# A change to a kernel

A Trainium2 kernel in raw Bass. Each change is traced through the code before it is run; then its result is given, and at the end why.

## The inputs

From the reference program:

~~~python
kernel_name = 'mk_cond_resid_d4_seqx_r4_29bfe0'
~~~

The reference program's inputs, by name, type and shape:

~~~text
x: float32 [64, 64, 256]
cond_1024: float32 [64, 256]
L0_cond_Wq: float32 [256, 256]
L0_cond_bq: float32 [256]
L0_cond_Wk_is: float32 [256, 256]
L0_cond_bk_is: float32 [256]
L0_cond_Wv_is: float32 [256, 256]
L0_cond_bv_is: float32 [256]
L0_cond_Wg: float32 [256, 1024]
L0_cond_bg: float32 [1024]
L0_cond_Wk_cs: float32 [256, 256]
L0_cond_bk_cs: float32 [256]
L0_cond_Wv_cs: float32 [256, 256]
L0_cond_bv_cs: float32 [256]
L0_cond_Wo_is: float32 [256, 256]
L0_cond_bo_is: float32 [256]
L0_cond_Wo_cs: float32 [256, 256]
L0_cond_bo_cs: float32 [256]
L0_cond_Wgate: float32 [512, 256]
L0_cond_bgate: float32 [256]
L0_cond_W1: float32 [256, 1024]
L0_cond_b1: float32 [1024]
L0_cond_W2: float32 [1024, 256]
L0_cond_b2: float32 [256]
L0_cond_ln1_g: float32 [256]
L0_cond_ln1_b: float32 [256]
L0_cond_ln2_g: float32 [256]
L0_cond_ln2_b: float32 [256]
L0_cond_Wout: float32 [256, 256]
L0_cond_bout: float32 [256]
L1_cond_Wx: float32 [256, 256]
L1_cond_Wh: float32 [256, 256]
L1_cond_b: float32 [256]
L2_cond_Wx: float32 [256, 1024]
L2_cond_Wh: float32 [256, 1024]
L2_cond_b: float32 [1024]
L3_cond_conv_b: float32 [256]
L3_cond_Wp: float32 [256, 128]
L3_cond_bp: float32 [128]
L3_cond_Ws: float32 [256, 64]
L3_cond_bs: float32 [64]
L3_cond_A_log: float32 [64]
L3_cond_dt_log: float32 [64]
L3_cond_Wo: float32 [64, 256]
L3_cond_bo: float32 [256]
~~~

## The kernel

This version passes the check below. Parts that the changes do not touch are left out, as marked.

~~~python
from contextlib import ExitStack
import concourse.bass as bass
from concourse import mybir
ALU = mybir.AluOpType
ACT = mybir.ActivationFunctionType
AX = mybir.AxisListType
F32 = mybir.dt.float32
BF16 = mybir.dt.bfloat16
P = 128
B, T, D = 64, 64, 256
H, DH, NK = 16, 16, 4
KT = D // P
HG = P // DH
CB = 8
CN = CB * T
NCH = B // CB
PAIRS = CB // 2
FF = 4 * D
FT = FF // P
# ... lines 20 to 23 left out
def cond_resid_kernel(nc, a, out):
    ctx = ExitStack()
    with ctx:
        def sem(name):
            return ctx.enter_context(nc.semaphore(name))
        arena = ctx.enter_context(nc.sbuf_tensor("arena", [P, 52800], F32))
        psum = ctx.enter_context(nc.psum_tensor("psum", [P, 8, 512], F32))
        taken = [0]
        def carve(*dims):
            n = 1
            for d in dims:
                n *= d
            v = arena[:, taken[0]:taken[0] + n]
            taken[0] += n
            assert taken[0] <= 52800, taken[0]
            names = "abcd"[:len(dims)]
            if len(dims) == 1:
                return v
            return v.rearrange(f"p ({' '.join(names)}) -> p {' '.join(names)}",
                               **{n: d for n, d in zip(names, dims)})
        ident = carve(P)
        xT_all = carve(KT, T, B)
        phase_start = taken[0]
        overlay = phase_start + (T + B) * D
        wq, wk, wv = carve(KT, D), carve(KT, D), carve(KT, D)
        w_is = carve(KT, 2 * D)
        w_cs = carve(KT, 2 * D)
        w1 = carve(KT, FF)
        w2 = carve(FT, D)
        wout = carve(KT, D)
        cols = carve(40)
# ... lines 55 to 73 stand in the diff
        lnb = carve(PAIRS, D)
        x1_res = carve(PAIRS, D)
        ffT = carve(KT, CN)
        hT = carve(FT, CN)
        xres = carve(KT, CN)
# ... lines 79 to 83 left out
        zT, qT, kT = carve(KT, CN), carve(KT, CN), carve(KT, CN)
        k_bd = carve(KT, HG, CN)
        x2T = hT[:, 4:4 + KT, :]
        wog_is = hT[:, 0:2, 0:D]
        wog_cs = hT[:, 0:2, D:2 * D]
        wgate = hT[:, 2:4, :].rearrange("p a b -> p (a b)").rearrange("p (k n) -> p k n", k=4)
        wg = hT[:, 4:8, :].rearrange("p a b -> p (a b)").rearrange("p (k n) -> p k n", k=KT)
# ... lines 91 to 102 stand in the diff
        NCOLS = 2 * (len(COLS0) - 1) + FT
        bgc = proj3[:, 0, 0:8]
# ... lines 105 to 107 left out
        s_ps = psum[:, 0:2, :]
        pT_ps = psum[:, 0:2, :].rearrange("p a (b n) -> p (a b) n", n=P)
# ... lines 110 to 117 stand in the diff
        ld_first = sem("ld_first")
        ld_cond = sem("ld_cond")
        ld_gate = sem("ld_gate")
# ... lines 121 to 129 stand in the diff
        gt_done = sem("gt_done")
        kcs_ps = sem("kcs_ps")
        kcs_done = sem("kcs_done")
        vcs_ps = sem("vcs_ps")
        vcs_done = sem("vcs_done")
        cst_ps = sem("cst_ps")
        cst_done = sem("cst_done")
        row_ps = sem("row_ps")
        row_done = sem("row_done")
# ... lines 139 to 145 left out
        pv_ps = sem("pv_ps")
        a_ps = sem("a_ps")
# ... lines 148 to 170 left out
        cspt_done = sem("cspt_done")
        ctx_done = sem("ctx_done")
# ... lines 173 to 181 left out
        gelu_done = sem("gelu_done")
        y_done = sem("y_done")
# ... lines 184 to 190 stand in the diff
        rstd1 = sem("rstd1")
        xh1 = sem("xh1")
# ... lines 193 to 201 left out
        def diag_rows(h):
            return slice(h * DH, (h + 1) * DH)
        kp = "(k p) n -> p k n"
        loads = []
        loads.append((wq, a["L0_cond_Wq"].rearrange(kp, p=P)))
        loads.append((wk, a["L0_cond_Wk_is"].rearrange(kp, p=P)))
        loads.append((wv, a["L0_cond_Wv_is"].rearrange(kp, p=P)))
        loads.append((zT, a["xT"].rearrange(kp, p=P)[:, :, 0:CN]))
        loads.append((cols[:, 0:NCOLS], a["cols0"]))
        first_loads, loads = loads, []
        loads.append((condT, a["condT"].rearrange(kp, p=P)))
        loads.append((wg, a["L0_cond_Wg"].rearrange(kp, p=P)))
        loads.append((bgc, a["bg_cols"]))
        loads.append((wvcs, a["L0_cond_Wv_cs"].rearrange(kp, p=P)))
        loads.append((wkcs, a["L0_cond_Wk_cs"].rearrange(kp, p=P)))
# ... lines 217 to 223 stand in the diff
        loads.append((wog_is, a["Wo_isT"].rearrange(kp, p=P)))
        loads.append((wog_cs, a["Wo_csT"].rearrange(kp, p=P)))
        loads.append((wgate, a["L0_cond_Wgate"].rearrange(kp, p=P)))
        gate_loads, loads = loads, []
        loads.append((w1, a["L0_cond_W1"].rearrange(kp, p=P)))
        loads.append((w2, a["L0_cond_W2"].rearrange(kp, p=P)))
        loads.append((wout, a["L0_cond_Wout"].rearrange(kp, p=P)))
        loads.append((ln1_g_row, a["L0_cond_ln1_g"].partition_broadcast(P)))
        loads.append((x1_b_row, a["L0_cond_ln1_b"].partition_broadcast(P)))
        loads.append((x1_res[:, 0, :], a["L0_cond_b2"].partition_broadcast(P)))
        loads.append((bias3[:, 2 * D:3 * D], a["L0_cond_bgate"].partition_broadcast(P)))
        LD_W = 16 * len(loads)
# ... lines 236 to 340 left out
        def sp_tail(sp):
            def load(landed, dst, src):
                sp.dma_start(dst, src).then_inc(landed, 16)
            sp.wait_ge(pv_ps, PAIRS * NCH)
# ... lines 345 to 358 left out
            sp.wait_ge(xout_done, KT * NCH)
# ... lines 360 to 362 left out
            def store(t):
                sp.wait_ge(x3n_done, t + 1)
                apart(sp)
                sp.dma_start(x3_dram[bass.ds(t - 1, 2)].rearrange("o b n -> (o b) n"), x3n).then_inc(st_x3, 16)
                for r in range(2):
                    sp.dma_start(x3r_dram[bass.ds(T - t - r, 1)].rearrange("o b n -> (o b) n"),
                                 x3n[B * r:B * (r + 1)]).then_inc(st_x3r, 16)
# ... lines 370 to 372 left out
            sp.wait_ge(st_x3r, 16 * LATE)
# ... lines 374 to 376 left out
            sp.wait_ge(st_x3, 8 * T)
            sp.wait_ge(st_x3r, 16 * T)
            load(ld_x3r, x3r[0:T - LATE], x3r_dram[0:T - LATE])
            sp.wait_ge(conv_ps, 16)
# ... lines 381 to 386 left out
            for g in range(8):
                sp.wait_ge(o_done, 2 * (g + 1))
                sp.dma_start(out_tiles[:, tiles(g), :], x3t[:, 4 * g:4 * g + 4, :]
                             ).then_inc(st_out, 16)
            sp.wait_ge(st_out, 16 * 8)
        def pe_tail(pe):
            mm = pe.matmul
# ... lines 394 to 525 left out
        def dve_tail(dve):
            tt = dve.tensor_tensor
            def cell(t):
# ... lines 529 to 531 left out
                tt(fc, ifo[:, 1, :], cc, ALU.mult).then_inc(fc_done, 1)
                dve.wait_ge(g_done, t + 1)
                tt(ig, ifo[:, 0, :], gg, ALU.mult).then_inc(ig_done, 1)
                dve.wait_ge(fc_done, t + 1)
                dve.wait_ge(ig_done, t + 1)
                tt(cc, fc, ig, ALU.add).then_inc(c_done, 1)
# ... lines 538 to 542 left out
            def layer1_out(t, r):
# ... lines 544 to 546 left out
                tt(x2s[r], h1T_ps, x1s[r], ALU.add).then_inc(x2_done, 1)
            def hidden(t, r):
                dve.wait_ge(tc_done, t + 1)
                dve.wait_ge(h2t_ps, t)
                tt(h2n, ifo[:, 2, :], tc, ALU.mult).then_inc(h2_done, 1)
# ... lines 552 to 558 left out
                tt(x3s[r], hT_ps, x2s[r], ALU.add).then_inc(x3_done, 1)
# ... lines 560 to 577 left out
            dve.scalar_tensor_tensor(out=cols3[:, 9:11], in0=cols3[:, 3:5], scalar=0.0, in1=cols3[:, 7:9],
                                     op0=ALU.max, op1=ALU.add).then_inc(col3, 1)
            dve.wait_ge(col3, 2)
            tt(cols3[:, 11:12], cols3[:, 9:10], cols3[:, 10:11], ALU.mult).then_inc(col3, 1)
# ... lines 582 to 590 left out
            dve.tensor_scalar(dd, dd, cols3[:, 12:13], None, ALU.mult).then_inc(col3, 1)
# ... lines 592 to 595 left out
            def softplus(j):
                r = j % 2
                dve.wait_ge(ln_done, j + 1)
                dve.scalar_tensor_tensor(out=bt[:, r, :], in0=bt[:, r, :], scalar=0.0, in1=soft[:, r, :], op0=ALU.max,
                                         op1=ALU.add).then_inc(sp_done, 1)
            def drive(j):
                dve.wait_ge(sp_done, j + 1)
                dve.scalar_tensor_tensor(out=u[:, j, :], in0=u[:, j, :], scalar=cols3[:, 10:11], in1=bt[:, j % 2, :],
                                         op0=ALU.mult, op1=ALU.mult).then_inc(v_done, 1)
# ... lines 605 to 610 left out
            def read_out(j):
# ... lines 612 to 614 left out
                tt(y3[:, j % 2, :], st3[:, j % 2, :], ct[:, j % 2, :], ALU.mult).then_inc(yy_done, 1)
            def out_add(m):
                dve.wait_ge(xb_done, m // 4 + 1)
                dve.wait_ge(yo_ps, m + 1)
                rows = x3t[:, 2 * m:2 * m + 2, :].rearrange("p a n -> p (a n)")
                tt(rows, psum[:, 2 + m % 4, :], rows, ALU.add).then_inc(o_done, 1)
            def copy_conv(j, g):
# ... lines 622 to 625 left out
                for k in range(KT):
                    dve.tensor_scalar(
                        cvT[g // 2][:, k, g % 2 * 256:(g % 2 + 1) * 256].rearrange("p (b t) -> p b t", t=T),
                        conv_t[:, :, k, :], cols3[:, 5 + k:6 + k], None, ALU.add).then_inc(cvt_done, 1)
# ... lines 630 to 660 left out
        def act_tail(act):
            ac = act.activation
            def gates(t, r):
# ... lines 664 to 666 left out
                ac(ifo, a2[:, 0:3], ACT.Sigmoid).then_inc(ifo_done, 1)
                ac(gg, a2[:, 3], ACT.Tanh).then_inc(g_done, 1)
            def layer1(t, r):
                act.wait_ge(a1_ps, t + 1)
                act.wait_ge(h1t_ps, t)
                ac(h1n, psum[:, r, 0:P], ACT.Tanh).then_inc(h1_done, 1)
            def cell_tanh(t):
                act.wait_ge(c_done, t + 1)
                ac(tc, cc, ACT.Tanh).then_inc(tc_done, 1)
            def rows(t):
# ... lines 677 to 679 left out
                ac(x3n, psum[:, 6, 0:D], ACT.Copy).then_inc(x3n_done, 2)
# ... lines 681 to 692 left out
            def log_part(dst, src, n0):
                ac(dst, src, ACT.Abs).then_inc(abs_done, 1)
                act.wait_ge(abs_done, n0 + 1)
                ac(dst, dst, ACT.Exp, scale=-1.0).then_inc(ex_done, 1)
# ... lines 697 to 704 left out
            for j in range(4):
# ... lines 706 to 711 left out
                ac(ct[:, r, :], psum[:, 7, :], ACT.Tanh, bias=cols3[:, 2:3]).then_inc(ct_done, 1)
        def pool_tail(pool):
# ... lines 714 to 735 left out
            for q in range(4):
                pool.wait_ge(ld_x3t, 16 * 17)
                pool.tensor_tensor(x3t[:, 8 * q:8 * q + 8, :], x3t[:, 8 * q:8 * q + 8, :],
                                   bo_row.unsqueeze(1).broadcast_to([P, 8, D]), ALU.add
# ... lines 740 to 750 left out
        def _(sp):
            def load(landed, dst, src):
                sp.dma_start(dst, src).then_inc(landed, 16)
            def load_zt(n):
# ... lines 755 to 767 stand in the diff
                sp.wait_ge(kt_done, KT * (c + 1))
                apart(sp)
                sp.wait_ge(scores_ps, PAIRS * c)
                for h in range(HG):
                    sp.dma_start(k_bd[diag_rows(h), :, h, :], kT[diag_rows(h)]).then_inc(ld_kbd, 16)
            for dst, dram in first_loads:
                load(ld_first, dst, dram)
            for dst, dram in cond_loads:
                load(ld_cond, dst, dram)
# ... lines 777 to 789 stand in the diff
                if q is not None:
                    sp.wait_ge(iz_done, PAIRS * q)
                    apart(sp)
                    load(ld_zn, z_nat, a["x_nat"].rearrange("(c i p) n -> c p i n", i=PAIRS, p=P)[q])
# ... lines 794 to 802 stand in the diff
        @block.tensor
        def _(pe):
            mm = pe.matmul
            def condition():
                for jk in range(NK * KT):
                    for k in range(KT):
                        x = mm(psum[:, 6, jk * B:(jk + 1) * B], wg[:, k, jk * P:(jk + 1) * P], condT[:, k, :],
                               start=k == 0, stop=k == 1)
                x.then_inc(gt_ps, 1)
# ... lines 812 to 820 stand in the diff
                    for k in range(KT):
                        x = mm(psum[:, 7, g * 256:(g + 1) * 256], wkcs[:, k, g * P:(g + 1) * P], gtT[:, :, k, :],
                               start=k == 0, stop=k == 1)
# ... lines 824 to 830 stand in the diff
                            x = mm(psum[:, 4 + i, m * D:(m + 1) * D], wt[:, k, m * P:(m + 1) * P], wgate[:, g0 + k, :],
                                   start=k == 0, stop=k == 1)
                x.then_inc(gm_ps, 1)
                for i, (w, b) in enumerate(((w_is, "bv_is"), (w_cs, "bv_cs"))):
                    for m in range(KT):
                        for k in range(KT):
# ... lines 837 to 845 stand in the diff
                        x = mm(psum[:, 7, i * D + k * P:i * D + (k + 1) * P], c_[:, k:k + 1].broadcast_to([P, P]),
                               ident, start=True, stop=True)
                for i, c_ in enumerate((c_is, c_cs)):
                    for k in range(KT):
                        x = mm(psum[:, 6, D:2 * D], c_[:, k:k + 1].broadcast_to([P, P]), wgate[:, 2 * i + k, :],
                               start=i + k == 0, stop=i + k == 2)
                x.then_inc(row_ps, 1)
                pe.wait_ge(pe_w, 2)
            def keys(n, q):
                pe.wait_ge(ld_zt, 16 * n)
                if q is not None:
                    pe.wait_ge(y_done, PAIRS * q + 2)
                else:
                    pe.wait_ge(v0_done, 4 * n)
                    pe.wait_ge(v1_done, 4 * n)
                for g in range(KT):
                    for k in range(KT):
                        x = mm(psum[:, 4 + g, :], wk[:, k, g * P:(g + 1) * P], zT[:, k, :], start=k == 0, stop=k == 1)
                    x.then_inc(kq_ps, 1)
            def queries(n, q):
                if q is not None:
                    pe.wait_ge(y_done, PAIRS * (q + 1))
                else:
                    pe.wait_ge(qt_done, KT * n)
                for g in range(KT):
                    for k in range(KT):
                        x = mm(psum[:, 6 + g, :], wq[:, k, g * P:(g + 1) * P], zT[:, k, :], start=k == 0, stop=k == 1)
                    x.then_inc(kq_ps, 1)
            def values(n):
                for i in range(2):
                    pe.wait_ge(kt_done, KT * n + i + 1)
                    for b in range(2):
                        for k in range(KT):
                            x = mm(psum[:, 4 + i, b * D:(b + 1) * D], zT[:, k, (2 * i + b) * P:(2 * i + b + 1) * P],
                                   wv[:, k, :], start=k == 0, stop=k == 1)
                    x.then_inc(v_ps, 1)
            def scores(c, p):
                if p == 0:
                    pe.wait_ge(qt_done, KT * (c + 1))
                    pe.wait_ge(ld_kbd, 16 * HG * (c + 1))
# ... lines 886 to 888 left out
                pe.wait_ge(cspt_done, 2 * (PAIRS * c + p))
                for g in range(KT):
# ... lines 891 to 893 left out
                    for half in range(2):
                        b = 2 * p + half
                        x = mm(s_ps[half * 64:half * 64 + 64, g, :], qT[:, g, b * T:(b + 1) * T],
                               k_bd[:, g, :, b * T:(b + 1) * T], start=False, stop=True)
                for g in range(KT):
                    for half in range(2):
                        b = 2 * p + half
                        x = mm(cs_ps[half * 64:half * 64 + 64, g * 32:(g + 1) * 32], qT[:, g, b * T:(b + 1) * T],
                               kcs_bd[:, g, :, b * NK:(b + 1) * NK], start=True, stop=True)
                x.then_inc(scores_ps, 1)
            def transposes(c, p):
# ... lines 905 to 908 left out
                pe.wait_ge(cspt_done, 2 * (PAIRS * c + p))
                apart(pe)
                pe.transpose(cspT_ps, cs_e.rearrange("p a b -> p (a b)"), ident).then_inc(pt_ps, 1)
            def pv(c, p):
# ... lines 913 to 935 stand in the diff
                    pe.wait_ge(x2t_done, KT * q)
# ... lines 937 to 939 left out
                bank = 4 + 2 * (i % 2)
# ... lines 941 to 952 stand in the diff
                    for i in range(PAIRS):
                        if k == 0:
                            pe.wait_ge(normalised, PAIRS * q + i + 1)
                        x = pe.transpose(psum[:, bank + k, i * P:(i + 1) * P], lnb[:, i, k * P:(k + 1) * P], ident)
                    x.then_inc(turned, 1)
            def ff_up(q, i):
# ... lines 959 to 965 left out
                for k in range(KT):
                    x = mm(psum[:, 4 + i % 4, :], w1[:, k, i * P:(i + 1) * P], ffT[:, k, :], start=k == 0, stop=k == 1)
                x.then_inc(ff_ps, 1)
            def ff_down(q, i):
                for k in range(FT):
# ... lines 971 to 976 left out
                    x = mm(psum[:, 4 + i, 0:D], hT[:, k, i * P:(i + 1) * P], w2[:, k, :], start=k == 0,
                           stop=k == FT - 1)
                x.then_inc(c_ps, 1)
            def out_proj(q, m):
                pe.wait_ge(x2t_done, KT * (q + 1))
                for k in range(KT):
                    x = mm(psum[:, 6 + m, :], wout[:, k, m * P:(m + 1) * P], x2T[:, k, :], start=k == 0, stop=k == 1)
                x.then_inc(wout_ps, 1)
            def step(c, q, n):
                nq = n if n is not None else NCH
                after = n + 1 if n is not None else NCH
                for p in range(PAIRS):
                    if c is not None:
# ... lines 990 to 1003 stand in the diff
                                project(q, i, nq)
# ... lines 1005 to 1022 left out
                    if q is not None:
                        if p == 0:
                            project(q, 3, nq)
                        if p == 1:
# ... lines 1027 to 1036 stand in the diff
                if q is not None:
                    pe.wait_ge(qt_done, KT * after)
                    pe.wait_ge(y_done, PAIRS * (q + 1))
                    turn(q, xh2, x2t_ps, 6)
            def first():
                pe.wait_ge(ld_first, LD_FIRST)
                keys(0, None)
                queries(0, None)
                values(0)
# ... lines 1046 to 1053 left out
        def values_of(i, half, h2):
            src = psum[64 * half:64 * half + 64, 4 + i, :].rearrange("p (b j h e) -> p b j h e", b=2, h=2, e=DH)
            return v_bd[64 * h2:64 * h2 + 64, 4 * i + half:4 * i + 4:2, :, h2, :], src[:, :, :, h2, :]
        def row_stats(dve, q, i, done, st):
            dve.wait_ge(done, PAIRS * q + i + 1)
            dve.bn_stats(bn6[:, i, :], lnb[:, i, :]).then_inc(st, 1)
        def layer_norm(dve, q, ks):
# ... lines 1061 to 1066 left out
            dve.tensor_scalar(ve, mv[:, :, 1], EPS, None, ALU.add).then_inc(ves, 1)
            dve.wait_ge(rs, q + 1)
            for i in range(PAIRS):
                dve.tensor_scalar(lnb[:, i, :], lnb[:, i, :], mv[:, i, 0:1], rstd[:, i:i + 1], ALU.subtract,
                                  ALU.mult).then_inc(xh, 1)
        @block.vector
        def _(dve):
            tt, ts = dve.tensor_tensor, dve.tensor_scalar
            def setup():
                dve.wait_ge(ld_cond, LD_COND)
                dve.tensor_copy(mask_l[:], ident[:, 0:T]).then_inc(mask_done, 1)
                dve.tensor_copy(mask_r[:], mask_f).then_inc(mask_done, 1)
# ... lines 1079 to 1088 stand in the diff
                       psum[:, 7, g * 256:(g + 1) * 256].rearrange("p (j b) -> p j b", b=B),
                       col("bk_cs", g), None, ALU.add).then_inc(kcs_done, 1)
            def gate_weights():
                dve.wait_ge(gm_ps, 1)
                for i, w in enumerate((w_is, w_cs)):
                    dve.tensor_copy(w[:, :, D:2 * D], psum[:, 4 + i, :].rearrange("p (m n) -> p m n", m=KT)
                                    ).then_inc(pe_w, 1)
                dve.wait_ge(cst_ps, 1)
                tt(c_is, psum[:, 6, 0:2], cols[:, COL["bo_is"]:COL["bo_is"] + 2], ALU.add).then_inc(cst_done, 1)
                tt(c_cs, psum[:, 6, 2:4], cols[:, COL["bo_cs"]:COL["bo_cs"] + 2], ALU.add).then_inc(cst_done, 1)
            def bias_rows():
                dve.wait_ge(ld_w, LD_W)
                tt(x1_b_row, x1_b_row, x1_res[:, 0, :], ALU.add).then_inc(half_done, 1)
                dve.wait_ge(row_ps, 1)
# ... lines 1103 to 1109 stand in the diff
                    dve.wait_ge(kq_ps, 4 * n + 3 + g)
                    ts(qT[:, g, :], psum[:, 6 + g, :], col("bq", g), None, ALU.add).then_inc(qt_done, 1)
                dve.wait_ge(pv_ps, PAIRS * n)
                dve.wait_ge(v_ps, 2 * n + 2)
                for half in range(2):
                    for h2 in range(2):
                        dst, src = values_of(1, half, h2)
                        dve.tensor_copy(dst, src).then_inc(v1_done, 1)
            s3 = s_ps.rearrange("p g (h k) -> p (g h) k", k=T)
            e3 = e.rearrange("p (h k) -> p h k", k=T)
            cs3 = cs_ps.rearrange("p (h j) -> p h j", j=NK)
            def maxima(c, p):
                dve.wait_ge(scores_ps, PAIRS * c + p + 1)
                dve.tensor_reduce(nmax, s3, AX.X, ALU.max).then_inc(nmax_done, 1)
                dve.tensor_reduce(csm, cs3, AX.X, ALU.max).then_inc(csmax_done, 1)
            def shift(c, p):
# ... lines 1126 to 1128 left out
                tt(e3, s3, nmax.unsqueeze(2).broadcast_to([P, H, T]), ALU.subtract).then_inc(sub_done, 1)
                dve.wait_ge(csmax_done, u)
                tt(cs_e, cs3, csm.unsqueeze(2).broadcast_to([P, H, NK]), ALU.subtract).then_inc(cssub_done, 1)
            def sums(c, p):
                u = PAIRS * c + p + 1
                dve.wait_ge(exp_done, u)
                dve.tensor_reduce(rsum, e3, AX.X, ALU.add).then_inc(rsum_done, 1)
                dve.wait_ge(csexp_done, u)
                dve.tensor_reduce(css, cs_e, AX.X, ALU.add).then_inc(cssum_done, 1)
# ... lines 1138 to 1140 left out
                tt(e3, e3, rinv.unsqueeze(2).broadcast_to([P, H, T]), ALU.mult).then_inc(p_done, 1)
# ... lines 1142 to 1144 left out
                tt(cs_e, cs_e, css.unsqueeze(2).broadcast_to([P, H, NK]), ALU.mult).then_inc(csp_done, 1)
            def copy_pT(c, p):
                dve.wait_ge(pt_ps, PAIRS * c + p + 1)
                dve.wait_ge(pv_ps, PAIRS * c + p)
                dve.tensor_copy(pT[:, 0:4, :], pT_ps[:, 0:4, :]).then_inc(pt0_done, 1)
            def add_bias(q, i):
                dve.wait_ge(a_ps, PAIRS * q + i + 1)
                dve.wait_ge(f_done, count(PAIRS * q + i - 1))
                banks = psum[:, 4 + 2 * (i % 2):6 + 2 * (i % 2), :].rearrange("p a n -> p (a n)")
                tt(proj3[:, i % 2], banks[:, 0:3 * D], bias3, ALU.add).then_inc(abias_done, 1)
            def fuse(q, i):
# ... lines 1156 to 1159 left out
                dve.scalar_tensor_tensor(out=x3[:, 1], in0=x3[:, 2], scalar=1.0, in1=x3[:, 1], op0=ALU.add,
                                         op1=ALU.mult).then_inc(gm_done, 1)
# ... lines 1162 to 1165 left out
                dve.scalar_tensor_tensor(out=lnb[:, i, :], in0=x3[:, 1], scalar=0.5, in1=x3[:, 0], op0=ALU.mult,
                                         op1=ALU.add).then_inc(f_done, 1)
# ... lines 1168 to 1172 left out
            def add_ff(q, i):
# ... lines 1174 to 1177 left out
                tt(lnb[:, i, :], psum[:, 4 + i, 0:D], x1_res[:, i, :], ALU.add).then_inc(y_done, 1)
            def residual(q):
                dve.wait_ge(ld_xr, 16 * (q + 1))
                for m in range(KT):
                    dve.wait_ge(wout_ps, KT * q + m + 1)
                    dve.scalar_tensor_tensor(
# ... lines 1184 to 1186 left out
                        op1=ALU.add).then_inc(xout_done, 1)
            def split_biases():
                dve.wait_ge(ld_bias, 32)
                dve.wait_ge(bones, 3)
                for i in range(3):
# ... lines 1192 to 1194 left out
                    if i < 2:
                        dve.tensor_copy(bpart, brow).then_inc(bpart_done, 1)
                        dve.wait_ge(bpart_done, 2 * i + 2)
                        tt(brow, brow, bpart, ALU.subtract).then_inc(brest_done, 1)
            def step(c, q, n):
                for p in range(PAIRS):
# ... lines 1201 to 1213 left out
                    if c is not None:
                        sums(c, p)
# ... lines 1216 to 1222 stand in the diff
                            fuse(q, 0)
                            add_bias(q, 2)
                        if p == 2:
                            add_ff(q, 0)
                        if p == 3:
                            row_stats(dve, q, 0, y_done, st2)
                            row_stats(dve, q, 1, y_done, st2)
                            add_ff(q, 2)
                            row_stats(dve, q, 2, y_done, st2)
# ... lines 1232 to 1237 stand in the diff
                            fuse(q, 1)
                            add_bias(q, 3)
# ... lines 1240 to 1267 left out
        def _(act):
            ac = act.activation
            def keys(n):
                act.wait_ge(ld_kbd, 16 * HG * n)
                for g in range(KT):
                    act.wait_ge(kq_ps, 4 * n + g + 1)
                    ac(kT[:, g, :], psum[:, 4 + g, :], ACT.Identity, bias=col("bk_is", g)).then_inc(kt_done, 1)
            def values(n):
                act.wait_ge(pv_ps, PAIRS * n)
                act.wait_ge(v_ps, 2 * n + 1)
                for half in range(2):
                    for h2 in range(2):
                        dst, src = values_of(0, half, h2)
                        ac(dst, src, ACT.Copy).then_inc(v0_done, 1)
            def exps(c, p):
                u = PAIRS * c + p + 1
                act.wait_ge(sub_done, u)
                ac(e, e, ACT.Exp, scale=SCALE).then_inc(exp_done, 1)
                act.wait_ge(cssub_done, u)
                ac(cs_e, cs_e, ACT.Exp, scale=SCALE).then_inc(csexp_done, 1)
            def copies(c, p):
                u = PAIRS * c + p + 1
                act.wait_ge(pt_ps, u)
                act.wait_ge(pv_ps, count(u - 1))
                ac(pT[:, 4:8, :], pT_ps[:, 4:8, :], ACT.Copy).then_inc(pt1_done, 1)
                if p == 0 and isinstance(c, int) and c == 0:
# ... lines 1294 to 1305 stand in the diff
                ac(g, g, ACT.Tanh, scale=0.5).then_inc(th_done, 1)
            def gelu(q, i):
# ... lines 1308 to 1313 left out
                ac(hT[:, i, :], psum[:, 4 + i % 4, :], ACT.Gelu, bias=cols[:, c0:c0 + 1]
                   ).then_inc(gelu_done, 1)
            def step(c, q, n):
# ... lines 1317 to 1324 stand in the diff
                            gate(q, 1)
                        if p == 1:
                            for i in range(4):
                                gelu(q, i)
                        if p == 2:
                            for i in range(5, 8):
# ... lines 1331 to 1336 stand in the diff
                            gate(q, 3)
                        if p == 1:
                            gelu(q, 4)
                    if n is not None and q is not None and p == 3:
# ... lines 1341 to 1346 stand in the diff
                act.wait_ge(half_done, 2)
                act.wait_ge(ld_first, LD_FIRST)
                keys(0)
                values(0)
# ... lines 1351 to 1353 left out
        def _(pool):
            tt = pool.tensor_tensor
            def spread_cond(c):
                pool.wait_ge(scores_ps, PAIRS * c)
                for g in range(KT):
# ... lines 1359 to 1368 stand in the diff
                pool.memset(ones, 1.0).then_inc(bones, 1)
# ... lines 1370 to 1379 left out
            def mix(q, i):
# ... lines 1381 to 1383 left out
                tt(x3[:, 1], x3[:, 1], x3[:, 0], ALU.subtract).then_inc(dd_done, 1)
# ... lines 1385 to 1387 left out
                tt(x3[:, 0], x3[:, 0], z_nat[:, i, :], ALU.add).then_inc(iz_done, 1)
            def tail(q, p):
                if p == 0:
# ... lines 1391 to 1393 left out
                    tt(rstd, ve, neg_half, ALU.pow).then_inc(rstd1, 1)
# ... lines 1395 to 1404 left out
                if p == 3:
                    pool.wait_ge(ve2, q + 1)
                    tt(rstd, ve, neg_half, ALU.pow).then_inc(rstd2, 1)
            def first():
                pool.memset(k_bd, 0.0).then_inc(zero_done, 1)
                pool.memset(cs_pT, 0.0).then_inc(zero_done, 1)
# ... lines 1411 to 1454 left out
~~~

## The check

Each version is built for the chip and then run in the instruction-level simulator with its race detector on. The run must end, and the outputs must be finite and agree with the reference within bounds. A version can fail by a data race, a semaphore race, a deadlock, NaN or inf, wrong values, a read of memory that it has not written, or a refusal by the build. The simulator fills memory that was never written with NaN and refuses most reads of bytes that still belong to an earlier tile. The race detector takes semaphore waits and drains, with what follows from them, as order. Queue order serves between TensorE's matmuls and transposes, except in the row-tile case below; on another engine it does not order a compute instruction's write after an earlier compute instruction's read, whatever the distance. It also counts as data races, when nothing orders them, two engines on one PSUM bank and 32-partition quadrant, reads included; two matmuls from different row tiles of one tiling mode into one bank and quadrant; and two Pool instructions in which different Q7 cores both read or both write the same 16 partitions, the cores being counted from each operand's start partition. A wait on an engine's compute instruction covers its earlier compute instructions. Most reads of SBUF or PSUM bytes last written under another tensor's name are refused, padding included.

## Change 1, to the kernel above

~~~diff
--- before.py
+++ after.py
@@ -55,19 +55,17 @@
         bias3 = carve(3 * D)
         ln1_g_row, x1_b_row = carve(D), carve(D)
         hmask = carve(HG)
-        vmask = carve(D)
+        par = carve(2)
         neg_half = carve(PAIRS)
         kcsT = carve(KT, B, NK)
         kcs_bd = carve(KT, HG, CB * NK)
-        vcs_rep = carve(PAIRS, D)
-        vcs_bd = carve(PAIRS, D)
+        vw = carve(PAIRS, 2 * D)
         v_bd = carve(CB, H // 2, 2, DH)
         e = carve(2 * 512)
         pT = carve(2 * PAIRS, P)
-        contexts = carve(2 * KT, CN)
-        ctxT, csxT = contexts[:, 0:KT], contexts[:, KT:2 * KT]
+        ctxT = carve(KT, CN)
         cs_e = carve(H, NK)
-        cs_pT = carve(P)
+        cs_pT = carve(PAIRS, P)
         stats = carve(5 * H)
         proj3 = carve(2, 3 * D)
         z_nat = carve(PAIRS, D)
@@ -91,12 +89,13 @@
         wkcs, wvcs = (xres[:, k, :].rearrange("p (k n) -> p k n", k=KT) for k in range(2))
         condT = z_nat[:, 0, 0:KT * B].rearrange("p (k n) -> p k n", k=KT)
         gtT = z_nat[:, 1:3, :].rearrange("p a b -> p (a b)").rearrange("p (j k b) -> p j k b", j=NK, k=KT)
-        vcs_nat = lnb[0:B]
+        vcsT = lnb.rearrange("p a b -> p (a b)").rearrange("p (h g m n) -> p h g m n", h=2, g=KT, m=2)
+        vw_stage = hT.rearrange("p (s r) n -> p s r n", s=2)
         mask_f = x1_res[:, 1, 0:T]
         c_is, c_cs = cols[:, 32:34], cols[:, 34:36]
         mask_l = ctx.enter_context(nc.sbuf_tensor("mask_l", [P, T], BF16))
         mask_r = ctx.enter_context(nc.sbuf_tensor("mask_r", [P, T], BF16))
-        vcs_dram = nc.dram_tensor("vcs_dram", (NK, B, D), F32, kind="Internal").ap()
+        vw_dram = nc.dram_tensor("vw_dram", (H * NK, B, 2 * D), F32, kind="Internal").ap()
         x3_dram = nc.dram_tensor("x3_dram", (T, B, D), F32, kind="Internal").ap()
         x3r_dram = nc.dram_tensor("x3r_dram", (T, B, D), F32, kind="Internal").ap()
         COL = {name: 2 * i for i, name in enumerate(COLS0)}
@@ -110,8 +109,6 @@
         ctx_ps = psum[:, 2, 0:256].rearrange("p (g n) -> p g n", g=KT)
         cs_ps = psum[:, 3, 0:64]
         cspT_ps = psum[0:64, 3, 64:192]
-        contexts_ps = psum[:, 2, :].rearrange("p (g n) -> p g n", n=P)
-        csx_ps = psum[:, 2, 256:512].rearrange("p (g n) -> p g n", g=KT)
         nmax, rsum, rinv, csm, css = (stats[:, i * H:(i + 1) * H] for i in range(5))
         passed = sem("passed")
         ld_w = sem("ld_w")
@@ -121,9 +118,12 @@
         ld_zt = sem("ld_zt")
         ld_zn = sem("ld_zn")
         ld_xr = sem("ld_xr")
-        ld_vcs = sem("ld_vcs")
+        ld_vw = sem("ld_vw")
         ld_kbd = sem("ld_kbd")
-        st_vcs = sem("st_vcs")
+        st_vw = [sem(f"st_vw_{m}") for m in range(2)]
+        vw_ps = sem("vw_ps")
+        vw_done = [sem(f"vw_done_{e}") for e in range(2)]
+        par_done = sem("par_done")
         pe_w = sem("pe_w")
         gm_ps = sem("gm_ps")
         gt_ps = sem("gt_ps")
@@ -184,7 +184,6 @@
         x2t_done = sem("x2t_done")
         xout_done = sem("xout_done")
         kcsbd_done = sem("kcsbd_done")
-        vcsbd_done = sem("vcsbd_done")
         st1 = sem("st1")
         mv1 = sem("mv1")
         ve1 = sem("ve1")
@@ -217,7 +216,6 @@
         loads.append((mask_f, a["mask"]))
         loads.append((hmask, a["hmask"]))
         loads.append((ident, a["ident"]))
-        loads.append((vmask, a["vmask"]))
         cond_loads, loads = loads, []
         loads.append((w_is[:, :, 0:D], a["L0_cond_Wo_is"].rearrange(kp, p=P)))
         loads.append((w_cs[:, :, 0:D], a["L0_cond_Wo_cs"].rearrange(kp, p=P)))
@@ -755,13 +753,18 @@
                 sp.wait_ge(v_ps, 2 * n)
                 apart(sp)
                 load(ld_zt, zT, a["xT"].rearrange(kp, p=P)[:, :, bass.ds(n * CN, CN)])
-            def load_vcs(c):
+            def store_vw(u):
+                m, g, odd = u // 4, u // 2 % 2, u % 2
+                for e in range(2):
+                    sp.wait_ge(vw_done[e], 2 * (u + 1))
+                dst = vw_dram.rearrange("(g r o j) (m b) n -> m g o j b r n", g=KT, r=4, o=2, m=2)[m, g, odd]
+                for j in range(NK):
+                    sp.dma_start(dst[j], vw_stage[32 * j:32 * j + 32, 1 - u % 2]).then_inc(st_vw[u % 2], 16)
+            def load_vw(c):
                 apart(sp)
-                src = vcs_dram.rearrange("j (i s) n -> s j i n", s=2)[:, :, bass.ds(c * PAIRS, PAIRS), :]
+                src = vw_dram.rearrange("q (i s) n -> s q i n", s=2)[:, :, bass.ds(c * PAIRS, PAIRS), :]
                 for half in range(2):
-                    for j in range(NK):
-                        sp.dma_start(vcs_rep[64 * half + j:64 * half + 64:NK],
-                                     src[half, j].unsqueeze(0).broadcast_to([H, PAIRS, D])).then_inc(ld_vcs, 16)
+                    sp.dma_start(vw[64 * half:64 * half + 64], src[half]).then_inc(ld_vw, 16)
             def spread_k(c):
                 sp.wait_ge(zero_done, 1)
                 apart(sp)
@@ -777,13 +780,17 @@
             spread_k(0)
             for dst, dram in gate_loads:
                 load(ld_gate, dst, dram)
-            sp.wait_ge(vcs_done, NK)
-            sp.dma_start(vcs_dram.rearrange("j b n -> b j n"), vcs_nat).then_inc(st_vcs, 16)
-            sp.wait_ge(st_vcs, 16)
-            load_vcs(0)
             load_zt(1)
             for dst, dram in loads:
                 load(ld_w, dst, dram)
+            for u in range(8):
+                store_vw(u)
+                if u == 3:
+                    for r in range(2):
+                        sp.wait_ge(st_vw[r], 128)
+                    load_vw(0)
+            for r in range(2):
+                sp.wait_ge(st_vw[r], 256)
             def step(c, q, n):
                 if n is not None and since(n, 2):
                     load_zt(n)
@@ -794,9 +801,10 @@
                     sp.wait_ge(xout_done, KT * q)
                     apart(sp)
                     load(ld_xr, xres, a["xT"].rearrange(kp, p=P)[:, :, bass.ds(q * CN, CN)])
+                if q is not None and c is not None:
+                    sp.wait_ge(a_ps, PAIRS * (q + 1))
+                    load_vw(c)
                 if n is not None:
-                    sp.wait_ge(vcsbd_done, n)
-                    load_vcs(n)
                     spread_k(n)
             pipeline(sp, lambda: None, step)
             sp_tail(sp)
@@ -812,9 +820,9 @@
                 pe.wait_ge(gt_done, 1)
                 pe.wait_ge(v0_done, 4)
                 pe.wait_ge(v1_done, 4)
-                for j in range(NK):
+                for g in range(KT):
                     for k in range(KT):
-                        x = mm(psum[0:B, 4 + j // 2, (j % 2) * D:(j % 2 + 1) * D], gtT[:, j, k, :], wvcs[:, k, :],
+                        x = mm(psum[:, 4, g * 256:(g + 1) * 256], wvcs[:, k, g * P:(g + 1) * P], gtT[:, :, k, :],
                                start=k == 0, stop=k == 1)
                 x.then_inc(vcs_ps, 1)
                 for g in range(KT):
@@ -824,7 +832,7 @@
                 x.then_inc(kcs_ps, 1)
             def gate_weights():
                 pe.wait_ge(ld_gate, LD_GATE)
-                pe.wait_ge(vcs_done, NK)
+                pe.wait_ge(vcs_done, 4)
                 for i, (wt, g0) in enumerate(((wog_is, 0), (wog_cs, 2))):
                     for m in range(KT):
                         for k in range(KT):
@@ -837,9 +845,22 @@
                             x = mm(psum[:, 6, 2 * i + m:2 * i + m + 1], w[:, k, m * P:(m + 1) * P], col(b, k),
                                    start=k == 0, stop=k == 1)
                 x.then_inc(cst_ps, 1)
+            def fold_values(u):
+                m, g, odd = u // 4, u // 2 % 2, u % 2
+                if u == 0:
+                    pe.wait_ge(pe_w, 2)
+                    pe.wait_ge(cst_done, 2)
+                for e in range(2):
+                    pe.wait_ge(vw_done[e], 2 * u)
+                for r in range(4):
+                    rows = slice(32 * r, 32 * r + 32)
+                    x = mm(psum[:, 4 + r, :], vcsT[rows, odd, g, m, :], w_cs[rows, g, :], start=True, stop=True)
+                x.then_inc(vw_ps, 1)
             def bias_rows():
                 pe.wait_ge(ld_w, LD_W)
                 pe.wait_ge(cst_done, 2)
+                for e in range(2):
+                    pe.wait_ge(vw_done[e], 2)
                 pe.wait_ge(kcs_done, 2)
                 for i, c_ in enumerate((c_is, c_cs)):
                     for k in range(KT):
@@ -913,23 +934,21 @@
                 if p == 0:
                     pe.wait_ge(v0_done, 4 * (c + 1))
                     pe.wait_ge(v1_done, 4 * (c + 1))
-                    pe.wait_ge(vcsbd_done, c + 1)
                 pe.wait_ge(pt0_done, PAIRS * c + p + 1)
                 pe.wait_ge(pt1_done, PAIRS * c + p + 1)
                 pe.wait_ge(ctx_done, PAIRS * c + p)
                 for g in range(KT):
                     for half in range(2):
                         for j in range(4):
-                            mm(ctx_ps[32 * j:32 * j + 32, g, half * 64:half * 64 + 64],
+                            x = mm(ctx_ps[32 * j:32 * j + 32, g, half * 64:half * 64 + 64],
                                v_bd[:, 2 * p + half, 4 * g + j].rearrange("p h e -> p (h e)"),
                                pT[:, 4 * g + j, half * 64:half * 64 + 64], start=True, stop=True)
-                pe.wait_ge(cspt_done, 2 * (PAIRS * c + p + 1))
-                for g in range(KT):
-                    x = mm(csx_ps[:, g, :], vcs_bd[:, p, g * P:(g + 1) * P], cs_pT[:], start=True, stop=True)
                 x.then_inc(pv_ps, 1)
             def project(q, i, nq):
                 if i == 0:
                     pe.wait_ge(ctx_done, PAIRS * (q + 1))
+                    pe.wait_ge(cspt_done, 2 * PAIRS * (q + 1))
+                    pe.wait_ge(ld_vw, 32 * (q + 1))
                     pe.wait_ge(v0_done, 4 * nq)
                     pe.wait_ge(v1_done, 4 * nq)
                 if i == 1:
@@ -941,12 +960,10 @@
                 t = slice(i * P, (i + 1) * P)
                 for k in range(KT):
                     mm(psum[:, bank, 0:D], ctxT[:, k, t], w_is[:, k, 0:D], start=k == 0, stop=k == 1)
-                for k in range(KT):
-                    mm(psum[:, bank, D:2 * D], csxT[:, k, t], w_cs[:, k, 0:D], start=k == 0, stop=k == 1)
+                mm(psum[:, bank, D:2 * D], cs_pT[:, i, :], vw[:, i, 0:D], start=True, stop=True)
                 for k in range(KT):
                     mm(psum[:, bank + 1, 0:D], ctxT[:, k, t], w_is[:, k, D:2 * D], start=k == 0, stop=False)
-                for k in range(KT):
-                    x = mm(psum[:, bank + 1, 0:D], csxT[:, k, t], w_cs[:, k, D:2 * D], start=False, stop=k == 1)
+                x = mm(psum[:, bank + 1, 0:D], cs_pT[:, i, :], vw[:, i, D:2 * D], start=False, stop=True)
                 x.then_inc(a_ps, 1)
             def turn(q, normalised, turned, bank):
                 for k in range(KT):
@@ -990,14 +1007,10 @@
                         scores(c, p)
                     if q is None and p == 0:
                         gate_weights()
+                    if q is None and p > 0:
+                        fold_values(2 * p - 2)
                     if q is None and p == 1:
                         bias_rows()
-                        keys(n, None)
-                    if q is None and p == 2:
-                        pe.wait_ge(row_done, 2)
-                        queries(n, None)
-                    if q is None and p == 3:
-                        values(n)
                     if q is not None:
                         if p == 0:
                             for i in range(3):
@@ -1027,10 +1040,22 @@
                             ff_up(q, 4)
                         if p == 2:
                             ff_down(q, 1)
+                    if q is None and p > 0:
+                        if p == 1:
+                            pe.wait_ge(row_done, 2)
+                        fold_values(2 * p - 1)
                     if n is not None and q is not None and p == 3:
                         keys(n, q)
                     if c is not None:
                         pv(c, p)
+                if q is None:
+                    fold_values(6)
+                    fold_values(7)
+                    for e in range(2):
+                        pe.wait_ge(vw_done[e], 16)
+                    keys(n, None)
+                    queries(n, None)
+                    values(n)
                 if n is not None and q is not None:
                     queries(n, q)
                     values(n)
@@ -1079,10 +1104,15 @@
                 dve.wait_ge(gt_ps, 1)
                 tt(gtT.rearrange("p j k b -> p (j k) b"), psum[:, 6, :].rearrange("p (a b) -> p a b", b=B),
                    bgc.unsqueeze(2).broadcast_to([P, NK * KT, B]), ALU.add).then_inc(gt_done, 1)
+                for odd in range(2):
+                    dve.tensor_reduce(par[:, odd:odd + 1], hmask[:, odd:HG:2], AX.X, ALU.add).then_inc(par_done, 1)
+                dve.wait_ge(par_done, 2)
                 dve.wait_ge(vcs_ps, 1)
-                for j in range(NK):
-                    dve.tensor_copy(vcs_nat[:, j, :], psum[0:B, 4 + j // 2, (j % 2) * D:(j % 2 + 1) * D]
-                                    ).then_inc(vcs_done, 1)
+                for odd in range(2):
+                    for g in range(KT):
+                        ts(vcsT[:, odd, g].rearrange("p m (j b) -> p m j b", j=NK),
+                           psum[:, 4, g * 256:(g + 1) * 256].rearrange("p (j m b) -> p m j b", j=NK, m=2),
+                           par[:, odd:odd + 1], None, ALU.mult).then_inc(vcs_done, 1)
                 dve.wait_ge(kcs_ps, 1)
                 for g in range(KT):
                     ts(kcsT[:, g].rearrange("p b j -> p j b"),
@@ -1103,7 +1133,12 @@
                 dve.tensor_copy(bias3[:, 0:2 * D], psum[:, 7, :]).then_inc(row_done, 1)
                 tt(bias3[:, 2 * D:3 * D], psum[:, 6, D:2 * D], bias3[:, 2 * D:3 * D], ALU.add
                    ).then_inc(row_done, 1)
-                dve.wait_ge(st_vcs, 16)
+            def fold_copy(u):
+                dve.wait_ge(vw_ps, u + 1)
+                if u > 1:
+                    dve.wait_ge(st_vw[u % 2], 64 * (u // 2))
+                for r in range(2):
+                    dve.tensor_copy(vw_stage[:, 1 - u % 2, r, :], psum[:, 4 + r, :]).then_inc(vw_done[0], 1)
             def qkv(n):
                 dve.wait_ge(scores_ps, PAIRS * n)
                 for g in range(KT):
@@ -1216,7 +1251,10 @@
                     if q is None and p == 0:
                         gate_weights()
                     if q is None and p == 1:
+                        fold_copy(0)
                         bias_rows()
+                    if q is None and p > 1:
+                        fold_copy(2 * p - 2)
                     if q is not None:
                         if p == 0:
                             add_bias(q, 1)
@@ -1232,6 +1270,11 @@
                             add_ff(q, 3)
                     if c is not None:
                         copy_pT(c, p)
+                    if q is None and p > 0:
+                        fold_copy(2 * p - 1)
+                    if q is None and p == 3:
+                        fold_copy(6)
+                        fold_copy(7)
                     if q is not None:
                         if p == 0:
                             row_stats(dve, q, 0, f_done, st1)
@@ -1294,12 +1337,18 @@
                     act.wait_ge(zero_done, 2)
                 for half in range(2):
                     d = slice(half * 64, half * 64 + 64)
-                    ac(cs_pT[d, d], cspT_ps[:, d], ACT.Copy).then_inc(cspt_done, 1)
+                    ac(cs_pT[d, p, d], cspT_ps[:, d], ACT.Copy).then_inc(cspt_done, 1)
             def copy_contexts(c, p):
                 act.wait_ge(pv_ps, PAIRS * c + p + 1)
                 if p == 0:
                     act.wait_ge(a_ps, PAIRS * c)
-                ac(contexts[:, :, p * P:(p + 1) * P], contexts_ps, ACT.Copy).then_inc(ctx_done, 1)
+                ac(ctxT[:, :, p * P:(p + 1) * P], ctx_ps, ACT.Copy).then_inc(ctx_done, 1)
+            def fold_copy(u):
+                act.wait_ge(vw_ps, u + 1)
+                if u > 1:
+                    act.wait_ge(st_vw[u % 2], 64 * (u // 2))
+                for r in range(2, 4):
+                    ac(vw_stage[:, 1 - u % 2, r, :], psum[:, 4 + r, :], ACT.Copy).then_inc(vw_done[1], 1)
             def gate(q, i):
                 act.wait_ge(abias_done, PAIRS * q + i + 1)
                 g = proj3[:, i % 2, 2 * D:3 * D]
@@ -1317,8 +1366,8 @@
                 for p in range(PAIRS):
                     if c is not None:
                         exps(c, p)
-                    if q is None and p == 1:
-                        keys(n)
+                    if q is None and p > 0:
+                        fold_copy(2 * p - 2)
                     if q is not None:
                         if p == 0:
                             gate(q, 0)
@@ -1331,6 +1380,8 @@
                                 gelu(q, i)
                     if c is not None:
                         copies(c, p)
+                    if q is None and p > 0:
+                        fold_copy(2 * p - 1)
                     if q is not None:
                         if p == 0:
                             gate(q, 2)
@@ -1341,6 +1392,10 @@
                         keys(n)
                     if c is not None:
                         copy_contexts(c, p)
+                if q is None:
+                    fold_copy(6)
+                    fold_copy(7)
+                    keys(n)
                 if n is not None:
                     values(n)
             def first():
@@ -1359,10 +1414,6 @@
                     tt(kcs_bd[:, g], kcsT[:, g, bass.ds(c * CB, CB), :].rearrange("p b j -> p (b j)").unsqueeze(1)
                        .broadcast_to([P, HG, CB * NK]), hmask.unsqueeze(2).broadcast_to([P, HG, CB * NK]),
                        ALU.mult).then_inc(kcsbd_done, 1)
-                pool.wait_ge(pv_ps, PAIRS * c)
-                pool.wait_ge(ld_vcs, 16 * 2 * NK * (c + 1))
-                tt(vcs_bd, vcs_rep, vmask.unsqueeze(1).broadcast_to([P, PAIRS, D]),
-                   ALU.mult).then_inc(vcsbd_done, 1)
             def clear_biases():
                 pool.wait_ge(ld_bias, 32)
                 pool.memset(bparts, 0.0).then_inc(bones, 1)
~~~

### Trace

1. The hunks, in order.
 - Carves: `vmask`, `vcs_rep`, `vcs_bd` and `contexts` go. `par` (2), `vw` (4x512) and `ctxT` (2x512) come in, and `cs_pT` grows to 4x128.
 - Views: `vcsT` over `lnb` as (h,g,m,n), `vw_stage` over `hT` as (s,r,n), and DRAM `vw_dram` (64,64,512).
 - PSUM: `contexts_ps` and `csx_ps` go.
 - Semaphores: `ld_vw`, `st_vw[2]`, `vw_ps`, `vw_done[2]`, `par_done` are new; `vcsbd_done` goes. The `vmask` load goes.
 - SP: `store_vw`, `load_vw`, a new order of first loads, and the per-step reload of `vw`.
 - PE: a transposed `vcs` product in bank 4, `fold_values` in banks 4 to 7, a shorter `pv`, a new `project`, and `keys/queries/values(1)` moved to the end of the first step.
 - DVE: `par`, masked copies into `vcsT`, `fold_copy` for banks 4 and 5.
 - ACT: `cs_pT[d, p, d]`, `ctxT`, `fold_copy` for banks 6 and 7, `keys(1)` moved.
 - Pool: the `vcs_bd` product goes.

2. Space. Removed: 256+1024+1024+2048+128 = 4480 words. Added: 2+2048+1024+512 = 3586. The arena shrinks, so the carve assertion stays satisfied.

3. The new `vcs` product. `mm(psum[:, 4, g * 256:(g + 1) * 256], wvcs[:, k, g * P:...], gtT[:, :, k, :])` puts value dimension on partitions and (j, b) on 256 columns: column 64j + b. The two groups in bank 4 run one after the other; the second `start` clears bits of a finished group, not its data. `condition` waits for `v0_done` and `v1_done` first. This closes.

4. The copy into `vcsT`. Each 256-word block `vcsT[:, odd, g]` has shape [P, m=2, n=128]. The destination is `.rearrange("p m (j b) -> p m j b", j=NK)`, shape [128, 2, 4, 32]. The source is `.rearrange("p (j m b) -> p j m b", j=NK, m=2)`, shape [128, 4, 2, 32]. Do the two walks agree? The destination walks m outermost, the source j outermost. The element counts are both 256, but the axes are not in the same order.

5. By hand, walking the elements in order. Both patterns are plain contiguous walks of 256 words, so word w goes to word w. Source word 32 is j=0, m=1, b=0 (batch 32, condition 0). It lands at destination word 32, which the view names m=0, j=1, b=0. Source word 64 is j=1, m=0 and lands where m=0, j=2 belongs. Source word 128 (j=2, m=0) lands at m=1, j=0. Only words 0 to 31 and 224 to 255 are in their right places.

6. Does a later read undo that order? `fold_values` uses `vcsT[rows, odd, g, m, :]` as stationary operand, so PSUM partition is n. `store_vw` sends `vw_stage[32 * j:32 * j + 32, ...]` to `dst[j]`, where `dst` comes from `"(g r o j) (m b) n -> m g o j b r n"` indexed by m. For m=0, partitions 32 to 63 are stored as condition 1 of batches 0 to 31, but hold condition 0 of batches 32 to 63. Nothing restores the order. `load_vw` then reads rows by the correct names, and `project` multiplies condition 1's probability with another batch's condition 0. The operand rows are finite but wrong.

7. Size of that error. The wrong rows feed `mm(psum[:, bank, D:2 * D], cs_pT[:, i, :], vw[:, i, 0:D], ...)` and the gate product in `bank + 1`, for three conditions of four in each half. That is the whole conditional attention path, mixed with `gate` into every row, so it is not a rounding difference. Whether the builder compares shapes in `tensor_scalar` is not shown; the code around it shows no mismatched elementwise pair either way.

8. Head and row indices otherwise. Rows 32r to 32r+31 of group g hold heads 8g+2r and 8g+2r+1; `par` keeps one of them, being the sum of `hmask` over even or odd columns. `vw_dram` index (g r o j) gives 4h + j, the order of `cs_e`'s columns after the transpose. These are right.

9. `fold_values` on PE. Four row tiles write four different banks, so the row-tile collision that the Trainium skill's PSUM page describes does not arise. u=0 waits `pe_w` 2 and `cst_done` 2; `kcs_done` precedes `pe_w` on DVE, which frees bank 7. Trip u waits `vw_done[e] >= 2u`; each engine adds 2 a trip, 16 after u=7, matching `pe.wait_ge(vw_done[e], 16)` before `keys(1)`.

10. Staging slots. u=0 writes `hT[:, 4:8]`, the dead `wg`. u=1 writes `hT[:, 0:4]`, over `wog_is`, `wog_cs`, `wgate`. `bias_rows` reads `wgate`, but `fold_values(1)` follows `pe.wait_ge(row_done, 2)` and both copies wait for `vw_ps` 2. u=2 waits `st_vw[0]` 64, u=4 waits 128; each store adds 4x16 to one parity, and the next store of that parity follows the copy. No ambiguous wait.

11. DRAM order and deadlock. After u=3 each `st_vw` must reach 128 (two stores), then `load_vw(0)` reads batches 0 to 7, all m=0. The other half is waited for at 256. On the first step, p=1: PE folds 0, DVE and ACT copy it, `bias_rows` follows with `vw_done` 2 met, then fold 1 waits for `row_done`, which DVE gives before `fold_copy(1)`. SP issues the `ld_w` loads before any `store_vw`. No cycle appears.

12. Reuse of `vw` and `cs_pT`. `load_vw(c)` follows `a_ps` at 4(q+1), and `project` waits `ld_vw` 32(q+1): load 0 gives 32, load 7 gives 256. `copies(c, p)` waits `pt_ps`; projections 0 to 2 are issued before the block where the transposes can stand, and slot 3 is rewritten at p=3, after `project(q, 3)` at p=0. `ctxT` is rewritten after `a_ps` 4c. The exact place of the transposes is left out, but the printed order leaves it room only after those projections.

13. Weighing. The printed waits show no race or cycle. The transposed axes in step 4 are certain on every schedule: the copy either runs as a straight 256-word copy and mixes conditions with batch halves, or is refused for unequal shapes. The refusal rests on an unseen builder check; the printed code itself gives finite, wrong outputs. Wrong values are forecast, with a build refusal as the main alternative.

Verdict before the run: it gives wrong values (chance of passing: 6 in 100).

### Result

The version passed the check. It also gave the right result on a Trainium2 chip.

## Why change 1 passed

A near version failed with a semaphore race:

~~~text
SemaphoreRace: Activation (I-4304) waits for semaphore $110 st_vw_0 >= 64, which can be met by SP (I-95) (incremented it to 16), SP (I-96) (incremented it to 32), SP (I-97) (incremented it to 48), SP (I-98) (incremented it to 64) and also by SP (I-101) (incremented it to 80), SP (I-102) (incremented it to 96), SP (I-103) (incremented it to 112), SP (I-104) (incremented it to 128): on hardware the wait may pass after either.
~~~

From that version to this one:

~~~diff
--- before.py
+++ after.py
@@ -760,5 +760,5 @@
                 dst = vw_dram.rearrange("(g r o j) (m b) n -> m g o j b r n", g=KT, r=4, o=2, m=2)[m, g, odd]
                 for j in range(NK):
-                    sp.dma_start(dst[j], vw_stage[32 * j:32 * j + 32, 1 - u % 2]).then_inc(st_vw[m], 16)
+                    sp.dma_start(dst[j], vw_stage[32 * j:32 * j + 32, 1 - u % 2]).then_inc(st_vw[u % 2], 16)
             def load_vw(c):
                 apart(sp)
@@ -786,8 +786,10 @@
             for u in range(8):
                 store_vw(u)
-                if u == 5:
-                    sp.wait_ge(st_vw[0], 16 * 16)
+                if u == 3:
+                    for r in range(2):
+                        sp.wait_ge(st_vw[r], 128)
                     load_vw(0)
-            sp.wait_ge(st_vw[1], 16 * 16)
+            for r in range(2):
+                sp.wait_ge(st_vw[r], 256)
             def step(c, q, n):
                 if n is not None and since(n, 2):
@@ -1135,5 +1137,5 @@
                 dve.wait_ge(vw_ps, u + 1)
                 if u > 1:
-                    dve.wait_ge(st_vw[(u - 2) // 4], 64 * ((u - 2) % 4 + 1))
+                    dve.wait_ge(st_vw[u % 2], 64 * (u // 2))
                 for r in range(2):
                     dve.tensor_copy(vw_stage[:, 1 - u % 2, r, :], psum[:, 4 + r, :]).then_inc(vw_done[0], 1)
@@ -1345,5 +1347,5 @@
                 act.wait_ge(vw_ps, u + 1)
                 if u > 1:
-                    act.wait_ge(st_vw[(u - 2) // 4], 64 * ((u - 2) % 4 + 1))
+                    act.wait_ge(st_vw[u % 2], 64 * (u // 2))
                 for r in range(2, 4):
                     ac(vw_stage[:, 1 - u % 2, r, :], psum[:, 4 + r, :], ACT.Copy).then_inc(vw_done[1], 1)
~~~

The easiest place to break was the reuse of the two `vw_stage` slots. Trip u=2 writes slot 1 again, so the four stores of u=0 must have finished reading it. DVE and ACT wait with `st_vw[u % 2], 64 * (u // 2)`.

In the near version `store_vw` incremented `st_vw[m]`, with m = u // 4, so u=0 to 3 all counted on `st_vw_0`. The stores of u=1 wait only for `vw_done`, not for the stores of u=0. Eight increments can then be in flight, and the wait for 64 can be met by a mix. The message names this pair of groups: SP I-95 to I-98 reach 64, and I-101 to I-104 go on to 128. The Trainium skill's DMA page gives the rule: one semaphore per in-flight slot, not one per stream.

With parity, the next increments of `st_vw[0]` after u=0 come from u=2. `store_vw(2)` waits for `vw_done[e]` at 6, which needs both engines' `fold_copy(2)`, and each of these has passed the wait for 64. One slot's four stores are thus in flight per semaphore. The totals fit: 128 each after u=3, before `load_vw(0)`, and 256 each after u=7. The near version on a chip: not run; by that page, a slot could be overwritten while still being read.

The trace in hindsight. Step 4 went wrong, and steps 5 to 7 and 13 follow from it. It took the masked `ts` copy into `vcsT` to walk m outermost on one side and j outermost on the other. The right values in the simulator and on the chip exclude that: a straight 256-word walk would put another condition, and often another batch half, into most rows, as step 5 itself counts. The two views must therefore pair the elements by axis, source word 32 (j=0, m=1) landing in block m=1.

What should have raised doubt is the agreement of the reader: each row tile's 32 rows, masked by `par`, are read as `vcsT[rows, odd, g, m, :]`, and `store_vw` takes `32 * j` partitions as condition j of half m, a layout written for a copy that permutes. The two `rearrange` strings needed a second, literal reading before the verdict rested on them.

Step 10 closed the real risk correctly, though in one short line: the next store of a parity follows the copy that waited.

To carry over. When staging slots are stored by several DMAs and rewritten, check that every increment which a rewriting engine's wait does not count is ordered after that wait or after the increments that it counted. A completion semaphore for each slot served for that here.
